# A change to a kernel

A Trainium2 kernel in Tile. Each change is traced through the code before it is run; then its result is given, and at the end why.

## The reference

~~~python
import numpy as np
import jax
import jax.numpy as jnp
def _softmax(x, axis=-1):
    return jax.nn.softmax(x, axis=axis)
def _gelu(x):
    return jax.nn.gelu(x, approximate=True)
def _silu(x):
    return jax.nn.silu(x)
def _sigmoid(x):
    return jax.nn.sigmoid(x)
def _layernorm(x, axis=-1, eps=1e-05):
    m = jnp.mean(x, axis=axis, keepdims=True)
    v = jnp.var(x, axis=axis, keepdims=True)
    return (x - m) / jnp.sqrt(v + eps)
def _scatter_add(tgt, idx, src, axis=0):
    return tgt.at[idx].add(src)
def _segment_sum(src, seg, n):
    return jax.ops.segment_sum(src, seg, n)
kernel_name = 'mk_cond_resid_d1_seqx_r2_4806c4'
def setup_inputs(seed: int=0):
    np.random.seed(seed)
    _w = jnp.asarray
    def _rec_inputs():
        import jax
        import jax.numpy as jnp
        _rk = jax.random.key(seed)
        x = 0.000341 + 1 * jax.random.normal(jax.random.fold_in(_rk, 1), (4, 1024, 512), jnp.float32)
        _lenS = 1024 - jax.random.randint(jax.random.fold_in(_rk, 7), (4,), 0, max(1, 1024 // 4) + 1, jnp.int32)
        _lenS2 = 1024 - jax.random.randint(jax.random.fold_in(_rk, 8), (4,), 0, max(1, 1024 // 4) + 1, jnp.int32)
        cond_512 = -0.003599 + 1.01223 * jax.random.normal(jax.random.fold_in(_rk, 11), (4, 256), jnp.float32)
        return (x, cond_512)
    x, cond_512 = _rec_inputs()
    def _L0_cond_setup():
        import jax, jax.numpy as jnp
        import numpy as np
        B, L, D = (8, 1024, 512)
        key = jax.random.key(seed)
        k0, k1, k2, k3 = jax.random.split(key, 4)
        hidden0 = jax.random.normal(k0, (B, D // 2), dtype=jnp.float32)
        hidden1 = jax.random.normal(k1, (B, D // 2), dtype=jnp.float32)
        x = jax.random.normal(k2, (B, L, D), dtype=jnp.float32)
        W = jax.random.normal(k3, (3 * D, D), dtype=jnp.float32) * (1.0 / np.sqrt(3 * D))
        b = jnp.zeros((D,), dtype=jnp.float32)
        return {'hidden0': hidden0, 'hidden1': hidden1, 'x': x, 'W': W, 'b': b}
    _L0_cond_all = _L0_cond_setup()
    _L0_cond_in = {k: v for k, v in _L0_cond_all.items() if k in ('W', 'b')}
    del _L0_cond_all
    return {'x': x, 'cond_512': cond_512, 'L0_cond_W': _L0_cond_in['W'], 'L0_cond_b': _L0_cond_in['b']}
def reference(x, cond_512, L0_cond_W, L0_cond_b):
    import jax
    import jax.numpy as jnp
    def _L0_cond_ref(hidden0, hidden1, x, W, b):
        import jax, jax.numpy as jnp
        import numpy as np
        B, L, D = (8, 1024, 512)
        hidden = jnp.concatenate([hidden0, hidden1], axis=-1)
        x_mean = jnp.mean(x, axis=1, keepdims=True)
        ones_L = jnp.ones((1, L, 1), dtype=x.dtype)
        fused = jnp.concatenate([x, x_mean * ones_L, hidden[:, None, :] * ones_L], axis=-1)
        relation = jax.nn.relu(jnp.einsum('bld,do->blo', fused, W) + b)
        return relation
    x = x + _L0_cond_ref(cond_512, cond_512, x, L0_cond_W, L0_cond_b)
    return x
_drawn_inputs = setup_inputs
def setup_inputs(seed=0):
    import zlib
    import numpy as np
    out = dict(_drawn_inputs(seed))
    spreads = {'L0_cond_b': (0.0, 0.1)}
    factors = {}
    for name, (base, spread) in spreads.items():
        noise = np.random.default_rng([zlib.crc32(name.encode()), seed]).standard_normal(out[name].shape)
        drawn = base * np.exp(spread * noise) if base else spread * noise
        out[name] = jnp.asarray(drawn.astype(out[name].dtype))
    for name, factor in factors.items():
        out[name] = (out[name] * factor).astype(out[name].dtype)
    return out
~~~

## The kernel

This version passes the check below.

~~~python
from contextlib import ExitStack
import random
import concourse.bass as bass
import concourse.tile as tile
from concourse import mybir
from concourse.masks import make_identity
from concourse._compat import with_exitstack
F32 = mybir.dt.float32
F32R = mybir.dt.float32r
BF16 = mybir.dt.bfloat16
AF = mybir.ActivationFunctionType
ALU = mybir.AluOpType
AX = mybir.AxisListType
PSUM = bass.MemoryType.PSUM
class Plan:
    HAND = 0.06
    PATIENCE = 0.08
    IDLE = 4.0
    ISSUE, LAND = 1.0, 0.8
    LAG, LAG_FROM, LAG_TO = 1.0, 28.0, 60.0
    LANES = 8
    CASES = ({"stretch": 1.1, "jitter": 0.15, "late": 0.8}, {"jitter": 0.1, "late": -0.6})
    FREE = {"pe": 3.0, "sp": 0.75, "act": 2.25, "dve": 1.3, "pool": 3.5}
    def __init__(self):
        self.tasks = {}
    def add(self, key, options, deps, emit, due=None, pipe=None, soft=()):
        assert key not in self.tasks, key
        self.tasks[key] = (options, list(deps), emit, due, pipe, list(soft))
    def prepare(self):
        keys = list(self.tasks)
        number = {k: n for n, k in enumerate(keys)}
        self.keys = keys
        self.options = [
            [(e.rstrip("!"), e == "pool" or e.endswith("!"), *t) for e, t in self.tasks[k][0].items()] for k in keys
        ]
        self.deps = [[number[d] for d in self.tasks[k][1]] for k in keys]
        self.soft = [[number[d] for d in self.tasks[k][5]] for k in keys]
        self.pipe = [self.tasks[k][4] for k in keys]
        self.users = [[] for _ in keys]
        later = [[] for _ in keys]
        for n in range(len(keys)):
            for d in self.deps[n]:
                self.users[d].append(n)
            for d in self.soft[n]:
                later[d].append(n)
        self.next = [u + v for u, v in zip(self.users, later)]
        self.left = [len(d) + len(v) for d, v in zip(self.deps, self.soft)]
        order, left = [], list(self.left)
        ready = [n for n, v in enumerate(left) if not v]
        while ready:
            n = ready.pop()
            order.append(n)
            for u in self.next[n]:
                left[u] -= 1
                if not left[u]:
                    ready.append(u)
        assert len(order) == len(keys), [keys[n] for n, v in enumerate(left) if v][:10]
        self.due = [0.0] * len(keys)
        for n in reversed(order):
            due, pipe = self.tasks[keys[n]][3], self.pipe[n]
            took = min(o[3] for o in self.options[n]) + (self.ISSUE + self.LAND + pipe if pipe else 0.0)
            v = [self.due[u] - took - self.HAND for u in self.users[n]] + [self.due[u] - 0.01 for u in later[n]]
            self.due[n] = min(v + ([due] if due is not None else []) or [1e3])
    def schedule(self, rank, weight=0.5, lean=None, jitter=0.0, stretch=1.0, late=0.0, order=None):
        rng = random.Random(1)
        free, pipe_free, landed = dict(self.FREE), 0.0, []
        lock, other = {"dve": 0.0, "pool": 0.0}, {"dve": "pool", "pool": "dve"}
        N = len(self.keys)
        left, end, by = list(self.left), [0.0] * N, [None] * N
        cause, last, last_pipe = [None] * N, {}, None
        ready, log = {}, []
        deps, hand = self.deps, self.HAND
        def arrival(n):
            found = []
            for o in self.options[n]:
                t, e = 0.0, o[0]
                for d in deps[n]:
                    v = end[d] if by[d] == e else end[d] + hand
                    if v > t:
                        t = v
                found.append((t, *o))
            return found
        if order is None:
            for n, v in enumerate(left):
                if not v:
                    ready[n] = arrival(n)
        for step in range(N):
            if order is None:
                could, first = [], None
                for n, found in ready.items():
                    best = None
                    for k, (t, e, locked, occ, lat) in enumerate(found):
                        s = free[e]
                        if t > s:
                            s = t
                        if locked and lock[other[e]] > s:
                            s = lock[other[e]]
                        v = s + lat + (lean[n] if k and lean else 0.0)
                        if best is None or v < best[0]:
                            best = (v, s, e, locked, occ, t, s + lat)
                    c = (best[1], rank[n], n, best)
                    could.append(c)
                    if first is None or c < first:
                        first = c
                engine = first[3][2]
                until = first[0] + max(self.PATIENCE, weight * first[3][4])
                s, _, n, (_, _, e, locked, occ, t, done) = min(
                    (c for c in could if c[3][2] == engine and c[0] <= until),
                    key=lambda c: (c[1] + self.IDLE * (c[0] - first[0]), c[0]),
                )
                del ready[n]
            else:
                e, n = order[step]
                t, e, locked, occ, lat = next(o for o in arrival(n) if o[1] == e)
                s = max(t, free[e], lock[other[e]] if locked else 0.0)
                more = 1.0 + jitter * rng.random() if e != "pe" else 1.0
                occ *= more
                done = s + lat * more
            free[e] = s + occ
            if locked:
                lock[e] = s + occ
            cause[n] = ("engine", last.get(e)) if s > t + 1e-6 else (
                "dep", max(deps[n], key=lambda d: end[d] + (hand if by[d] != e else 0.0)) if deps[n] else None)
            last[e] = n
            log.append((s, e, n))
            by[n] = e
            if self.pipe[n] is not None:
                if len(landed) >= self.LANES and landed[-self.LANES] > s:
                    s = landed[-self.LANES]
                    free[e] = s + occ
                    cause[n] = ("pipe", last_pipe)
                held = self.pipe[n] * stretch + (late if last_pipe is None else 0.0)
                if pipe_free > s + self.ISSUE and last_pipe is not None:
                    cause[n] = ("pipe", last_pipe)
                pipe_free = max(s + self.ISSUE, pipe_free) + held
                last_pipe = n
                done = pipe_free + self.LAND + (self.LAG if self.LAG_FROM < pipe_free < self.LAG_TO else 0.0)
                landed.append(done)
                by[n] = "dma"
            end[n] = done
            if order is None:
                for u in self.next[n]:
                    left[u] -= 1
                    if not left[u]:
                        ready[u] = arrival(u)
        self.end, self.cause, self.by = end, cause, by
        return max(end), log
    def search(self, rounds, seed=0, weight=0.5):
        rng = random.Random(seed)
        def state(rank, lean):
            makespan, log = self.schedule(rank, weight, lean)
            kept = self.end, self.cause, self.by
            order = [(e, n) for _, e, n in log]
            late = [self.schedule(None, order=order, **case)[0] for case in self.CASES]
            return [(makespan + sum(late)) / (1 + len(late)), rank, lean, log, *kept, makespan]
        now = found = state(list(self.due), [0.0] * len(self.due))
        for turn in range(rounds):
            heat = 0.25 * (1.0 - turn / rounds)
            rank, lean, end, cause, by = list(now[1]), list(now[2]), now[4], now[5], now[6]
            if rng.random() < 0.5:
                n = max(range(len(end)), key=lambda n: end[n])
                far, share = rng.choice((0.3, 1.0, 3.0)), rng.choice((0.1, 0.4, 0.8))
                while n is not None:
                    why, d = cause[n]
                    if why != "dep" and by[n] != "pe" and rng.random() < share:
                        rank[n] -= far * rng.random()
                        if d is not None and rng.random() < 0.3:
                            rank[d] += far * rng.random()
                    n = d
            else:
                far, share = rng.choice((0.5, 1.5, 4.0)), rng.choice((0.01, 0.05, 0.2))
                a = rng.uniform(0.0, 90.0)
                b = a + rng.choice((10.0, 30.0, 100.0))
                for n in range(len(rank)):
                    if a < end[n] < b and rng.random() < share:
                        rank[n] += far * rng.uniform(-1, 1)
                        if len(self.options[n]) > 1 and rng.random() < 0.5:
                            lean[n] = rng.choice((-1.5, -0.5, 0.0, 0.5, 1.5))
            new = state(rank, lean)
            if new[0] <= now[0] + heat * rng.random():
                now = new
                if new[0] < found[0]:
                    found = new
        return found[0], found[3], found[7]
@with_exitstack
def kernel_body(
    ctx: ExitStack,
    tc: tile.TileContext,
    x: bass.AP,
    cond: bass.AP,
    W: bass.AP,
    b: bass.AP,
    out: bass.AP,
):
    nc = tc.nc
    B, L, D = x.shape
    H = cond.shape[1]
    P = 128
    Q = 32
    NQ = P // Q
    J = D // P
    KH = H // P
    NK = L // P
    NT = B * NK
    LAST = NT - 1
    HALF = D // 2
    G = 4
    S_BUFS = 14
    O_BANKS = 5
    Z_BUFS = 3
    X_BUFS = 5
    O_BUFS = 12
    N_WARM = 5
    PARK = 8
    ALONE = NT - 2
    FOLD = (1,2,3)
    FINE = 4
    ROUNDS, SEED, WEIGHT = 2500, 1, 0.5
    const = ctx.enter_context(tc.tile_pool(name="const", bufs=1))
    xpool = ctx.enter_context(tc.tile_pool(name="xpool", bufs=X_BUFS))
    zpool = ctx.enter_context(tc.tile_pool(name="zpool", bufs=Z_BUFS))
    spool = ctx.enter_context(tc.tile_pool(name="spool", bufs=S_BUFS))
    small = ctx.enter_context(tc.tile_pool(name="small", bufs=2))
    opool = ctx.enter_context(tc.tile_pool(name="opool", bufs=O_BUFS))
    ps_o = ctx.enter_context(tc.tile_pool(name="ps_o", bufs=O_BANKS, space=PSUM))
    ps_x = ctx.enter_context(tc.tile_pool(name="ps_x", bufs=2, space=PSUM))
    ps_b = ctx.enter_context(tc.tile_pool(name="ps_b", bufs=1, space=PSUM))
    ctx.enter_context(tc.manual_schedule())
    plan = Plan()
    nc_of = {"pe": nc.tensor, "dve": nc.vector, "act": nc.scalar, "pool": nc.gpsimd, "sp": nc.sync}
    xv = x.rearrange("r (k p) d -> r p k d", p=P)
    ov = out.rearrange("r (k p) d -> r p k d", p=P)
    zv = x.rearrange("r (n t) (i d) -> r i t n d", t=Q, i=NQ)
    Wv = W.rearrange("(s p j) o -> s p j o", p=P, j=J)
    warm = const.tile([P, 512], BF16, name="warm")
    nc.vector.memset(warm, 0.0)
    one = const.tile([P, 1], F32, name="one")
    nc.vector.memset(one, 1.0)
    table_warm = const.tile([P, 1], F32, name="table_warm")
    nc.scalar.activation(table_warm, one, AF.Relu)
    ident = const.tile([P, P], F32, name="ident")
    make_identity(nc, ident)
    sums = const.tile([P, B, J, 4], F32, name="sums")
    nc.vector.memset(sums, 0.0)
    pw = ps_b.tile([P, 512], F32, tag="b", name="pw")
    def fill():
        nc.tensor.matmul(pw, lhsT=warm[:, :P], rhs=warm, start=True, stop=True)
    for _ in range(N_WARM):
        fill()
    b_sb = const.tile([P, D], F32, name="b_sb")
    nc.gpsimd.memset(b_sb, 0.0)
    ones32 = const.tile([P, P], F32, name="ones32")
    nc.gpsimd.memset(ones32, 1.0 / L)
    ones = const.tile([P, P], F32R, name="ones")
    nc.gpsimd.tensor_copy(ones, ones32)
    units = [(0, 0, 1), (0, 1, 1), (0, 2, 2), (0, 4, 4)]
    units += [(r, k, G) for r in range(1, B) for k in range(0, NK, G)]
    BY_PE = (0, 1, 2, 3)
    unit_of = {(r, k0 + i): u for u, (r, k0, n) in enumerate(units) for i in range(n)}
    first_tile = [r * NK + k0 for r, k0, n in units]
    units_of_row = [[u for u, v in enumerate(units) if v[0] == r] for r in range(B)]
    by_z = [u for u in range(len(units)) if u not in BY_PE]
    pieces = []
    for u, (r, k0, n) in enumerate(units):
        pieces += [(u, tuple(range(J)))] if n == 1 else [(u, (j,)) for j in range(J)]
    piece_of = {(u, j): c for c, (u, js) in enumerate(pieces) for j in js}
    def in_sbuf(c):
        u, js = pieces[c]
        return u not in BY_PE and js[0] % 2 == 1
    def made(t, j):
        if t < FINE:
            return [("product", t, j, n) for n in range(3)]
        return [("product", t, j)] + ([("product", t, j, "right")] if t == LAST else [])
    xs, zs, w_src = {}, {}, {}
    w_mean = const.tile([P, J, D], F32, name="w_mean")
    c_sb = const.tile([B, H], F32, name="c_sb")
    def load_x(g, i=0, n=G):
        r, k = divmod(g * G, NK)
        if not i:
            xs[g] = xpool.tile([P, G, D], F32, tag="x", name=f"x{g}")
        nc.sync.dma_start(out=xs[g][:, i : i + n], in_=xv[r, :, k + i : k + i + n, :])
    def x_tile(t):
        return xs[t // G][:, t % G, :]
    def x_here(t):
        return ("x", 0, min(t, 2)) if t < G else ("x", t // G, 0)
    def load_z(u, i):
        r, k0, n = units[u]
        if not i:
            zs[u] = zpool.tile([P, G * NQ, P], F32, tag="z", name=f"z{u}")
        i = (0, 2, 1, 3)[i]
        nc.sync.dma_start(
            out=zs[u][i * Q : (i + 1) * Q, : n * NQ],
            in_=zv[r, i, :, k0 * NQ : (k0 + n) * NQ, :],
        )
    def load_w(j):
        if not j:
            w_src["x"] = xpool.tile([P, J, D], F32, tag="x", name="w_x")
        nc.sync.dma_start(out=w_src["x"][:, j, :], in_=Wv[0, :, j])
    def load_cond():
        w_src["cond"] = xpool.tile([P, 2, KH, D], F32, tag="x", name="w_cond")
        nc.sync.dma_start(
            out=w_src["cond"], in_=W[2 * D : 3 * D].rearrange("(s h p) o -> p s h o", p=P, h=KH)
        )
    SP = {"sp": (0.42, 0.42)}
    MB = 2.66
    first_loads = [
        (("x", 0, 0), 0.8, lambda e: load_x(0, 0, 1)),
        (("w", 0), 1.5, lambda e: load_w(0)),
        (("x", 0, 1), 1.0, lambda e: load_x(0, 1, 1)),
        (("w", 1), 0.9, lambda e: load_w(1)),
        (("w", 2), 0.7, lambda e: load_w(2)),
        (("w", 3), 0.7, lambda e: load_w(3)),
        (("x", 0, 2), 1.6, lambda e: load_x(0, 2, 2)),
        (("c",), 0.05, lambda e: nc.sync.dma_start(out=c_sb, in_=cond)),
        (("b",), 0.05, lambda e: nc.sync.dma_start(out=b_sb[0:1, :], in_=b.rearrange("(o d) -> o d", o=1))),
        (("x", 1, 0), MB, lambda e: load_x(1)),
    ]
    chain = []
    for key, cost, emit in first_loads:
        plan.add(key, SP, [], emit, pipe=cost, soft=chain)
        chain = [key]
    after_first = chain
    plan.add(("w_cond",), SP, [], lambda e: load_cond(), pipe=3.1, soft=[("z", by_z[0], NQ - 1)])
    plan.add(("w_mean",), SP, [], lambda e: nc.sync.dma_start(out=w_mean, in_=Wv[1]), pipe=3.1, soft=[("w_cond",)])
    chain = after_first
    for n, u in enumerate(by_z):
        for i in range(NQ):
            deps = []
            if n >= Z_BUFS:
                deps = [("turn", c) for c in range(len(pieces)) if pieces[c][0] == by_z[n - Z_BUFS]]
            plan.add(("z", u, i), SP, deps, lambda e, u=u, i=i: load_z(u, i), pipe=MB / 2 * units[u][2] / G,
                     soft=chain)
            chain = [("z", u, i)] + ([("w_mean",)] if not n and i == NQ - 1 else [])
    x_slots = [0, "w", "cond"] + list(range(1, NT // G))
    chain = [("w_mean",)]
    for n, g in list(enumerate(x_slots))[4:]:
        deps = []
        if n >= X_BUFS:
            v = x_slots[n - X_BUFS]
            deps = ([("w_hi", j) for j in range(J)] + [("w_lo", j) for j in range(J)] if v == "w" else
                    [("add_cond", k) for k in range(KH)] if v == "cond" else
                    [("finished", v * G + i) for i in range(G)])
        plan.add(("x", g, 0), SP, deps, lambda e, g=g: load_x(g), pipe=MB, soft=chain)
        chain = [("x", g, 0)]
    w_hi = const.tile([P, J, D], F32R, name="w_hi")
    w_lo = const.tile([P, J, D], F32R, name="w_lo")
    def split_w_hi(e, j):
        if e == "act":
            nc.scalar.activation(w_hi[:, j, :], w_src["x"][:, j, :], AF.Copy)
        else:
            nc.vector.tensor_copy(w_hi[:, j, :], w_src["x"][:, j, :])
    def split_w_lo(e, j):
        nc_of[e].tensor_tensor(
            w_lo[:, j, :], w_src["x"][:, j, :], w_hi[:, j, :].bitcast(F32), ALU.subtract
        )
    for j in range(J):
        plan.add(("w_hi", j), {"act": (0.54, 0.63), "dve!": (0.37, 0.43)}, [("w", j)],
                 lambda e, j=j: split_w_hi(e, j))
        plan.add(("w_lo", j), {"dve!": (0.6, 0.69)}, [("w_hi", j)],
                 lambda e, j=j: split_w_lo(e, j))
    hi, lo, xT = {}, {}, {}
    def turn(c):
        u, js = pieces[c]
        n = units[u][2]
        if in_sbuf(c):
            v = xT[c] = spool.tile([P, G * P], F32, tag="xs", bufs=2, name=f"xT{c}")
        else:
            v = xT[c] = ps_x.tile([P, G * P], F32, tag="x", name=f"xT{c}")
        if u in BY_PE:
            for i in range(n):
                x_t = x_tile(first_tile[u] + i).rearrange("p (a j) -> p j a", j=J)
                for m, j in enumerate(js):
                    nc.tensor.transpose(v[:, (m * n + i) * P : (m * n + i + 1) * P], x_t[:, j], ident)
        else:
            nc.vector.transpose(
                v[:, : n * P].rearrange("p (n t) -> p n t", t=Q),
                zs[u].rearrange("p n (a j) -> p n j a", j=J)[:, : n * NQ, js[0], :],
            )
    def split_hi(c):
        u, js = pieces[c]
        r, m = units[u][0], units[u][2] * len(js) * P
        s = units_of_row[r].index(u)
        hi[c] = spool.tile([P, G * P], F32R, tag="hi", name=f"hi{c}")
        lo[c] = spool.tile([P, G * P], F32R, tag="lo", name=f"lo{c}")
        nc.scalar.activation(
            hi[c][:, :m], xT[c][:, :m], AF.Copy,
            accum_out=sums[:, r, js[0], s : s + 1] if units[u][2] > 1 else None,
        )
    def add_up(c):
        u, js = pieces[c]
        r = units[u][0]
        s = units_of_row[r].index(u)
        v = xT[c][:, : len(js) * P].rearrange("p (j t) -> p j t", t=P)
        nc.vector.tensor_reduce(sums[:, r, js[0] : js[-1] + 1, s], v, AX.X, ALU.add)
    def split_lo(e, c):
        u, js = pieces[c]
        m = units[u][2] * len(js) * P
        nc_of[e].tensor_tensor(
            lo[c][:, :m], xT[c][:, :m], hi[c][:, :m].bitcast(F32), ALU.subtract
        )
    kinds = {True: [], False: []}
    for c, (u, js) in enumerate(pieces):
        r, k0, n = units[u]
        whole = n == 1
        deps = ([x_here(t) for t in range(first_tile[u], first_tile[u] + n)]
                if u in BY_PE else [("z", u, i) for i in range(NQ)])
        same = kinds[in_sbuf(c)]
        if len(same) >= 2:
            deps.append(("lo", same[-2]))
            if units[pieces[same[-2]][0]][2] == 1:
                deps.append(("sum", same[-2]))
        same.append(c)
        w = n * len(js)
        plan.add(("turn", c), {"pe": (0.12 * w, 0.12 * w + 0.17)} if u in BY_PE else {"dve": (1.1, 1.13)}, deps,
                 lambda e, c=c: turn(c), soft=[("turn", c - 1)] if c else [])
        deps = [("turn", c)]
        if c >= S_BUFS:
            v, js_v = pieces[c - S_BUFS]
            deps += [d for i in range(units[v][2]) for j in js_v for d in made(first_tile[v] + i, j)]
        a = 0.07 + 0.1055 * w + (0.0 if whole else 0.2) + (0.05 if in_sbuf(c) else 0.0)
        plan.add(("hi", c), {"act": (a, a + 0.09)}, deps,
                 lambda e, c=c: split_hi(c), soft=[("hi", c - 1)] if c else [])
        a = 0.13 + 0.12 * w
        plan.add(("lo", c), {"pool": (1.25, 1.3)} if in_sbuf(c) else {"dve": (a, a + 0.06)}, [("hi", c)],
                 lambda e, c=c: split_lo(e, c), soft=[("w_lo", 0)] if c == 1 else [])
        if whole:
            plan.add(("sum", c), {"dve": (0.09 + 0.14 * w, 0.14 + 0.14 * w)}, [("turn", c)], lambda e, c=c: add_up(c),
                     soft=[("w_lo", 0)])
    wc = const.tile([P, KH, D], F32, name="wc")
    cT = const.tile([P, KH, B], F32, name="cT")
    acc, halves, his, los, totals, biases, pbs = {}, {}, {}, {}, {}, {}, {}
    def turn_cond():
        pbs["c"] = ps_b.tile([P, 512], F32, tag="b", name="pt")
        for h in range(KH):
            nc.tensor.transpose(
                pbs["c"][:, h * B : (h + 1) * B], c_sb[:, h * P : (h + 1) * P], ident[:B, :B]
            )
    def copy_cond():
        nc.vector.tensor_scalar(
            cT, pbs["c"][:, : KH * B].rearrange("p (h b) -> p h b", h=KH), float(L), None, ALU.mult
        )
    def add_cond(k):
        nc.gpsimd.tensor_tensor(wc[:, k], w_src["cond"][:, 0, k], w_src["cond"][:, 1, k], ALU.add)
    def cond_term(r, k):
        nc.vector.scalar_tensor_tensor(acc[r], wc[:, k], cT[:, k, r : r + 1], acc[r], ALU.mult, ALU.add)
    def total(r):
        totals[r] = small.tile([P, J], F32, tag="tot", name=f"tot{r}")
        nc.vector.tensor_reduce(totals[r], sums[:, r], AX.X, ALU.add)
    def acc_start(r):
        acc[r] = ps_b.tile([P, D], F32, tag="b", name=f"acc{r}")
        nc.scalar.activation(acc[r], b_sb, AF.Copy, scale=float(L))
    def mean_term(r, j):
        nc.vector.scalar_tensor_tensor(
            acc[r], w_mean[:, j, :], totals[r][:, j : j + 1], acc[r], ALU.mult, ALU.add
        )
    def acc_hi(r):
        his[r] = small.tile([P, D], F32R, tag="acc_hi", bufs=1, name=f"acc_hi{r}")
        nc.scalar.activation(his[r], acc[r], AF.Copy)
    def acc_lo(r):
        los[r] = small.tile([P, D], F32R, tag="acc_lo", bufs=1, name=f"acc_lo{r}")
        nc.vector.tensor_tensor(los[r], acc[r], his[r].bitcast(F32), ALU.subtract)
    def half(r):
        halves[r] = small.tile([P // 2, D], F32, tag="half", bufs=1, name=f"half{r}")
        nc.scalar.activation(halves[r], acc[r][P // 2 :], AF.Copy)
    def fold(r):
        nc.vector.tensor_tensor(acc[r][: P // 2], acc[r][: P // 2], halves[r], ALU.add)
    def folded_hi(r):
        his[r] = small.tile([P, D], F32R, tag="acc_hi", bufs=1, name=f"acc_hi{r}")
        nc.scalar.activation(his[r][: P // 2], acc[r][: P // 2], AF.Copy)
    def folded_lo(r):
        nc.vector.tensor_tensor(
            his[r][P // 2 :], acc[r][: P // 2], his[r][: P // 2].bitcast(F32), ALU.subtract
        )
    def bias_product(r):
        pbs[r] = ps_b.tile([P, D], F32, tag="b", name=f"pb{r}")
        parts = (his[r],) if r in FOLD else (his[r], los[r])
        for n, v in enumerate(parts):
            nc.tensor.matmul(pbs[r], lhsT=ones, rhs=v, start=not n, stop=n == len(parts) - 1)
    def bias_copy(r):
        biases[r] = small.tile([P, D], F32, tag="bias", name=f"bias{r}")
        nc.scalar.activation(biases[r], pbs[r], AF.Copy)
    plan.add(("cT_pe",), {"pe": (0.15, 0.3)}, [("c",)], lambda e: turn_cond(), soft=made(0, J - 1))
    plan.add(("cT",), {"dve": (0.07, 0.1)}, [("cT_pe",)], lambda e: copy_cond())
    for k in range(KH):
        plan.add(("add_cond", k), {"pool": (1.25, 1.3)}, [("w_cond",)], lambda e, k=k: add_cond(k))
    for r in range(B):
        deps = [("sum" if units[u][2] == 1 else "hi", c) for c, (u, js) in enumerate(pieces) if units[u][0] == r]
        plan.add(("total", r), {"dve": (0.1, 0.15)}, deps, lambda e, r=r: total(r),
                 soft=[("mean", r - 1, J - 1)] if r else [])
        plan.add(("acc_start", r), {"act": (0.54, 0.63)}, [("bias", r - 1)] if r else [("b",), ("cT",)],
                 lambda e, r=r: acc_start(r))
        done = [("acc_start", r)]
        for k in range(KH):
            plan.add(("cond_term", r, k), {"dve": (0.74, 0.8)}, done + [("add_cond", k), ("cT",)],
                     lambda e, r=r, k=k: cond_term(r, k))
            done = [("cond_term", r, k)]
        done += [("total", r), ("w_mean",)]
        for j in range(J):
            plan.add(("mean", r, j), {"dve": (0.74, 0.8)}, done, lambda e, r=r, j=j: mean_term(r, j))
            done = [("mean", r, j)]
        if r in FOLD:
            plan.add(("half", r), {"act": (0.49, 0.58)}, done, lambda e, r=r: half(r))
            plan.add(("fold", r), {"dve": (0.6, 0.66)}, [("half", r)], lambda e, r=r: fold(r))
            plan.add(("acc_hi", r), {"act": (0.54, 0.63)}, [("fold", r)], lambda e, r=r: folded_hi(r))
            plan.add(("acc_lo", r), {"dve": (0.6, 0.66)}, [("acc_hi", r)], lambda e, r=r: folded_lo(r))
        else:
            plan.add(("acc_hi", r), {"act": (0.54, 0.63)}, done, lambda e, r=r: acc_hi(r))
            plan.add(("acc_lo", r), {"dve": (0.6, 0.66)}, [("acc_hi", r)], lambda e, r=r: acc_lo(r))
        a = 0.235 if r in FOLD else 0.47
        plan.add(("pb", r), {"pe": (a, a + 0.17)}, [("acc_lo", r)], lambda e, r=r: bias_product(r))
        plan.add(("bias", r), {"act": (0.49, 0.58)}, [("pb", r)], lambda e, r=r: bias_copy(r))
    pos, outs, issued = {}, {}, {}
    passes = ((0, 0), (1, 0), (0, 1))
    def operands(t, j, n):
        r, k = divmod(t, NK)
        u = unit_of[r, k]
        p = piece_of[u, j]
        c = pieces[p][1].index(j) * units[u][2] + k - units[u][1]
        return (hi, lo)[passes[n][0]][p][:, c * P : (c + 1) * P], (w_hi, w_lo)[passes[n][1]][:, j]
    def bank(t, h=None):
        if (t, h) not in pos:
            pos[t, h] = ps_o.tile([P, D], F32, tag="po", name=f"po{t}_{h}")
        return pos[t, h]
    def columns(h):
        return slice(0, D) if h is None else slice(h * HALF, (h + 1) * HALF)
    def preload(h):
        for n, v in enumerate((his,) if B - 1 in FOLD else (his, los)):
            nc.tensor.matmul(bank(LAST, h)[:, :HALF], lhsT=ones, rhs=v[B - 1][:, columns(h)], start=not n, stop=False)
    def product(t, j, ns=(0, 1, 2), h=None):
        v = bank(t, h)
        for n in ns:
            a, m = operands(t, j, n)
            m = m[:, columns(h)]
            i = issued[t, h] = issued.get((t, h), 0) + 1
            nc.tensor.matmul(
                v[:, : m.shape[-1]], lhsT=a, rhs=m, start=(t < LAST and i == 1),
                stop=(i == 3 * J),
            )
    def o_tile(t):
        if t not in outs:
            outs[t] = opool.tile([P, D], F32, tag="o", name=f"o{t}")
        return outs[t]
    def keep(t):
        nc.scalar.activation(o_tile(t), bank(t), AF.Copy)
    def add_bias(e, t):
        o = o_tile(t)
        nc_of[e].tensor_tensor(o, o if t < PARK else bank(t), biases[t // NK], ALU.add)
    def relu(t):
        nc.scalar.activation(outs[t], outs[t], AF.Relu)
    def add_x(e, t):
        nc_of[e].tensor_tensor(outs[t], outs[t], x_tile(t), ALU.add)
    def relu_add_x(t, h=None):
        d = columns(h)
        v = outs[t] if t < LAST else bank(t, h)[:, :HALF]
        nc.vector.scalar_tensor_tensor(o_tile(t)[:, d], v, 0.0, x_tile(t)[:, d], ALU.max, ALU.add)
    def store(t, h=None):
        r, k = divmod(t, NK)
        d = columns(h)
        nc.sync.dma_start(out=ov[r, :, k, d], in_=outs[t][:, d])
    MM = 0.2345
    STEP = 3 * MM
    def due(t, j, n=0, h=0):
        return 6.5 + (t * J + j) * STEP + n * MM + h * J * STEP / 2
    for t in range(NT):
        r, k = divmod(t, NK)
        u = unit_of[r, k]
        for h in (0, 1) if t == LAST else (None,):
            first = [("freed", t - O_BANKS + (h or 0))] if t >= O_BANKS else []
            chain = made(t, J - 1)[:1] if h else made(t - 1, 0)[:1] if t else []
            if t == LAST:
                plan.add(("preload", h), {"pe": (0.118, 0.29) if B - 1 in FOLD else (0.235, 0.4)},
                         first + [("acc_lo", B - 1)],
                         lambda e, h=h: preload(h), soft=chain)
                first, chain = [], [("preload", h)]
            for j in range(J):
                c = piece_of[u, j]
                if t < FINE:
                    need = ([("hi", c), ("w_hi", j)], [("lo", c), ("w_hi", j)], [("hi", c), ("w_lo", j)])
                    for n in range(3):
                        plan.add(("product", t, j, n), {"pe": (MM, MM + 0.17)},
                                 need[n] + (first if j + n == 0 else []),
                                 lambda e, t=t, j=j, n=n: product(t, j, (n,)), due=due(t, j, n),
                                 soft=[("product", t, 0, 0)] if j + n else chain)
                    continue
                key = ("product", t, j) + (("right",) if h else ())
                cost = STEP if h is None else STEP / 2
                plan.add(key, {"pe": (cost, cost + 0.17)},
                         [("hi", c), ("lo", c), ("w_hi", j), ("w_lo", j)] + (first if not j else []),
                         lambda e, t=t, j=j, h=h: product(t, j, h=h), due=due(t, j, 0, h or 0),
                         soft=[key[:2] + (0,) + key[3:]] if j else chain)
    for t in range(NT):
        r, k = divmod(t, NK)
        room = [("stored", t - O_BUFS)] if t >= O_BUFS else []
        chain = [("freed", t - 1)] if t else []
        done = [d for j in range(J) for d in made(t, j)]
        if t == LAST:
            for h in (0, 1):
                deps = [d for d in done if (len(d) > 3) == bool(h)] + [x_here(t)] + (room if not h else [])
                plan.add(("finished", t, h), {"dve": (0.4, 0.42)}, deps, lambda e, t=t, h=h: relu_add_x(t, h),
                         due=due(t, J, 0, h), soft=[("finished", t, 0)] if h else chain)
                plan.add(("stored", t, h), SP, [("finished", t, h)], lambda e, t=t, h=h: store(t, h), pipe=MB / 8)
            continue
        if t < PARK:
            plan.add(("freed", t), {"act": (0.49, 0.58)}, done + room, lambda e, t=t: keep(t), soft=chain)
            plan.add(("biased", t), {"pool": (1.25, 1.3)}, [("freed", t), ("bias", r)],
                     lambda e, t=t: add_bias(e, t))
        elif t < ALONE:
            plan.add(("freed", t), {"dve": (0.6, 0.66)}, done + room + [("bias", r)],
                     lambda e, t=t: add_bias(e, t), soft=chain)
        else:
            plan.add(("freed", t), {"dve": (0.6, 0.66)}, done + room + [("bias", r)],
                     lambda e, t=t: add_bias(e, t), soft=chain)
            plan.add(("finished", t), {"dve!": (0.74, 0.8)}, [("freed", t), x_here(t)],
                     lambda e, t=t: relu_add_x(t), due=due(t + 1, 2))
        if t < ALONE:
            plan.add(("relu", t), {"act": (0.54, 0.63)}, [("biased" if t < PARK else "freed", t)],
                     lambda e, t=t: relu(t))
            plan.add(("finished", t), {"pool": (1.25, 1.3)} | ({"dve!": (0.62, 0.68)} if t >= NT - 6 else {}),
                     [("relu", t), x_here(t)],
                     lambda e, t=t: add_x(e, t),
                     due=due(t + (14 if t < PARK else 4), J))
        plan.add(("stored", t), SP, [("finished", t)], lambda e, t=t: store(t),
                 pipe=MB / 4, due=due(t + (17 if t < PARK else 7), J))
    plan.prepare()
    value, log, makespan = plan.search(ROUNDS, SEED, WEIGHT)
    pe_free, opened = 99.0, True
    for s, e, n in log:
        key = plan.keys[n]
        opened = opened and key[0] != "cT_pe"
        if e == "pe":
            if opened and s - pe_free > 0.35:
                for _ in range(int((s - pe_free - 0.1) / 0.43)):
                    fill()
            pe_free = s + plan.tasks[key][0][e][0]
        plan.tasks[key][2](e)
    return plan, (value, makespan), log
_INS = ["x", "cond_512", "L0_cond_W", "L0_cond_b"]
_OUTS = [((4, 1024, 512), "float32")]
def kernel(**inputs):
    import numpy as _np
    import concourse.bacc as _bacc
    import concourse.tile as _tile
    from concourse import mybir as _mybir
    from concourse.bass_utils import run_bass_kernel_spmd as _run
    nc = _bacc.Bacc("TRN2", target_bir_lowering=False, num_devices=1)
    arrays, args = {}, []
    for name in _INS:
        a = _np.ascontiguousarray(inputs[name])
        arrays[f"in_{name}_dram"] = a
        args.append(nc.dram_tensor(f"in_{name}_dram", a.shape, _mybir.dt.from_np(a.dtype), kind="ExternalInput").ap())
    for i, (shape, dtype) in enumerate(_OUTS):
        dt = _mybir.dt.from_np(_np.dtype(dtype))
        args.append(nc.dram_tensor(f"out_{i}_dram", shape, dt, kind="ExternalOutput").ap())
    with _tile.TileContext(nc) as tc:
        kernel_body(tc, *args)
    r = _run(nc, [arrays], core_ids=[0])
    return r.results[0]["out_0_dram"]
~~~

## The check

Each version is built for the chip and then run in the instruction-level simulator with its race detector on. The run must end, and the outputs must be finite and agree with the reference within bounds. A version can fail by a data race, a semaphore race, a deadlock, NaN or inf, wrong values, a read of memory that it has not written, or a refusal by the build. The simulator fills memory that was never written with NaN and refuses most reads of bytes that still belong to an earlier tile. Tile gives a tile its slot at its first write; tiles of one tag take their slots in the order in which the code first writes them, while other ready work may be reordered; a deadlock over slots is found when the kernel is built.

## Change 1, to the kernel above

~~~diff
--- before.py
+++ after.py
@@ -20,7 +20,7 @@
     LAG, LAG_FROM, LAG_TO = 1.0, 28.0, 60.0
     LANES = 8
     CASES = ({"stretch": 1.1, "jitter": 0.15, "late": 0.8}, {"jitter": 0.1, "late": -0.6})
-    FREE = {"pe": 3.0, "sp": 0.75, "act": 2.25, "dve": 1.3, "pool": 3.5}
+    FREE = {"pe": 3.0, "sp": 0.75, "act": 2.7, "dve": 1.3, "pool": 3.5}
     def __init__(self):
         self.tasks = {}
     def add(self, key, options, deps, emit, due=None, pipe=None, soft=()):
@@ -215,7 +215,7 @@
     ALONE = NT - 2
     FOLD = (1,2,3)
     FINE = 4
-    ROUNDS, SEED, WEIGHT = 2500, 1, 0.5
+    ROUNDS, SEED, WEIGHT = 2500, 3, 0.5
     const = ctx.enter_context(tc.tile_pool(name="const", bufs=1))
     xpool = ctx.enter_context(tc.tile_pool(name="xpool", bufs=X_BUFS))
     zpool = ctx.enter_context(tc.tile_pool(name="zpool", bufs=Z_BUFS))
@@ -236,6 +236,8 @@
     nc.vector.memset(warm, 0.0)
     one = const.tile([P, 1], F32, name="one")
     nc.vector.memset(one, 1.0)
+    c_sb = const.tile([B, H], F32, name="c_sb")
+    nc.scalar.dma_start(out=c_sb, in_=cond)
     table_warm = const.tile([P, 1], F32, name="table_warm")
     nc.scalar.activation(table_warm, one, AF.Relu)
     ident = const.tile([P, P], F32, name="ident")
@@ -273,7 +275,6 @@
         return [("product", t, j)] + ([("product", t, j, "right")] if t == LAST else [])
     xs, zs, w_src = {}, {}, {}
     w_mean = const.tile([P, J, D], F32, name="w_mean")
-    c_sb = const.tile([B, H], F32, name="c_sb")
     def load_x(g, i=0, n=G):
         r, k = divmod(g * G, NK)
         if not i:
@@ -305,15 +306,14 @@
     MB = 2.66
     first_loads = [
         (("x", 0, 0), 0.8, lambda e: load_x(0, 0, 1)),
-        (("w", 0), 1.5, lambda e: load_w(0)),
-        (("x", 0, 1), 1.0, lambda e: load_x(0, 1, 1)),
-        (("w", 1), 0.9, lambda e: load_w(1)),
+        (("w", 0), 2.1, lambda e: load_w(0)),
+        (("x", 0, 1), 0.7, lambda e: load_x(0, 1, 1)),
+        (("w", 1), 0.68, lambda e: load_w(1)),
         (("w", 2), 0.7, lambda e: load_w(2)),
         (("w", 3), 0.7, lambda e: load_w(3)),
-        (("x", 0, 2), 1.6, lambda e: load_x(0, 2, 2)),
-        (("c",), 0.05, lambda e: nc.sync.dma_start(out=c_sb, in_=cond)),
+        (("x", 0, 2), 1.37, lambda e: load_x(0, 2, 2)),
         (("b",), 0.05, lambda e: nc.sync.dma_start(out=b_sb[0:1, :], in_=b.rearrange("(o d) -> o d", o=1))),
-        (("x", 1, 0), MB, lambda e: load_x(1)),
+        (("x", 1, 0), 2.95, lambda e: load_x(1)),
     ]
     chain = []
     for key, cost, emit in first_loads:
@@ -411,7 +411,7 @@
                 deps.append(("sum", same[-2]))
         same.append(c)
         w = n * len(js)
-        plan.add(("turn", c), {"pe": (0.12 * w, 0.12 * w + 0.17)} if u in BY_PE else {"dve": (1.1, 1.13)}, deps,
+        plan.add(("turn", c), {"pe": (0.12 * w, 0.12 * w + 0.17) if u else (0.85, 1.0)} if u in BY_PE else {"dve": (1.1, 1.13)}, deps,
                  lambda e, c=c: turn(c), soft=[("turn", c - 1)] if c else [])
         deps = [("turn", c)]
         if c >= S_BUFS:
@@ -425,10 +425,10 @@
                  lambda e, c=c: split_lo(e, c), soft=[("w_lo", 0)] if c == 1 else [])
         if whole:
             plan.add(("sum", c), {"dve": (0.09 + 0.14 * w, 0.14 + 0.14 * w)}, [("turn", c)], lambda e, c=c: add_up(c),
-                     soft=[("w_lo", 0)])
+                     soft=[("w_lo", 1)])
     wc = const.tile([P, KH, D], F32, name="wc")
     cT = const.tile([P, KH, B], F32, name="cT")
-    acc, halves, his, los, totals, biases, pbs = {}, {}, {}, {}, {}, {}, {}
+    acc, halves, his, los, totals, terms, biases, conds, pbs = {}, {}, {}, {}, {}, {}, {}, {}, {}
     def turn_cond():
         pbs["c"] = ps_b.tile([P, 512], F32, tag="b", name="pt")
         for h in range(KH):
@@ -441,14 +441,19 @@
         )
     def add_cond(k):
         nc.gpsimd.tensor_tensor(wc[:, k], w_src["cond"][:, 0, k], w_src["cond"][:, 1, k], ALU.add)
-    def cond_term(r, k):
-        nc.vector.scalar_tensor_tensor(acc[r], wc[:, k], cT[:, k, r : r + 1], acc[r], ALU.mult, ALU.add)
+    def weigh(r, k):
+        terms[r, k] = small.tile([P, D], F32, tag="term", bufs=3, name=f"term{r}_{k}")
+        nc.scalar.activation(terms[r, k], wc[:, k], AF.Copy, scale=cT[:, k, r : r + 1])
+    def add_term(r, k):
+        if not k:
+            conds[r] = small.tile([P, D], F32, tag="cond", name=f"cond{r}")
+        nc.gpsimd.tensor_tensor(conds[r], conds[r] if k else b_sb, terms[r, k], ALU.add)
     def total(r):
         totals[r] = small.tile([P, J], F32, tag="tot", name=f"tot{r}")
         nc.vector.tensor_reduce(totals[r], sums[:, r], AX.X, ALU.add)
     def acc_start(r):
         acc[r] = ps_b.tile([P, D], F32, tag="b", name=f"acc{r}")
-        nc.scalar.activation(acc[r], b_sb, AF.Copy, scale=float(L))
+        nc.scalar.activation(acc[r], conds[r], AF.Copy)
     def mean_term(r, j):
         nc.vector.scalar_tensor_tensor(
             acc[r], w_mean[:, j, :], totals[r][:, j : j + 1], acc[r], ALU.mult, ALU.add
@@ -479,22 +484,32 @@
     def bias_copy(r):
         biases[r] = small.tile([P, D], F32, tag="bias", name=f"bias{r}")
         nc.scalar.activation(biases[r], pbs[r], AF.Copy)
-    plan.add(("cT_pe",), {"pe": (0.15, 0.3)}, [("c",)], lambda e: turn_cond(), soft=made(0, J - 1))
+    plan.add(("b_scaled",), {"pool": (1.0, 1.05)}, [("b",)],
+             lambda e: nc.gpsimd.tensor_scalar(b_sb, b_sb, float(L), None, ALU.mult))
+    plan.add(("cT_pe",), {"pe": (0.15, 0.3)}, [], lambda e: turn_cond(), soft=[("turn", 0)])
     plan.add(("cT",), {"dve": (0.07, 0.1)}, [("cT_pe",)], lambda e: copy_cond())
     for k in range(KH):
         plan.add(("add_cond", k), {"pool": (1.25, 1.3)}, [("w_cond",)], lambda e, k=k: add_cond(k))
+    w_done = []
     for r in range(B):
+        prev = []
+        for k in range(KH):
+            deps = [("add_cond", k), ("cT",)]
+            if len(w_done) >= 3:
+                deps.append(w_done[-3])
+            plan.add(("weigh", r, k), {"act": (0.68, 0.74)}, deps, lambda e, r=r, k=k: weigh(r, k),
+                     soft=[("weigh",) + w_done[-1][1:]] if w_done else [])
+            deps = [("weigh", r, k)] + (prev if k else [("b_scaled",)] + ([("acc_start", r - 2)] if r >= 2 else []))
+            plan.add(("term", r, k), {"pool": (1.25, 1.3)}, deps, lambda e, r=r, k=k: add_term(r, k),
+                     soft=w_done[-1:])
+            prev = [("term", r, k)]
+            w_done.append(("term", r, k))
         deps = [("sum" if units[u][2] == 1 else "hi", c) for c, (u, js) in enumerate(pieces) if units[u][0] == r]
         plan.add(("total", r), {"dve": (0.1, 0.15)}, deps, lambda e, r=r: total(r),
                  soft=[("mean", r - 1, J - 1)] if r else [])
-        plan.add(("acc_start", r), {"act": (0.54, 0.63)}, [("bias", r - 1)] if r else [("b",), ("cT",)],
+        plan.add(("acc_start", r), {"act": (0.54, 0.63)}, prev + ([("bias", r - 1)] if r else [("cT",)]),
                  lambda e, r=r: acc_start(r))
-        done = [("acc_start", r)]
-        for k in range(KH):
-            plan.add(("cond_term", r, k), {"dve": (0.74, 0.8)}, done + [("add_cond", k), ("cT",)],
-                     lambda e, r=r, k=k: cond_term(r, k))
-            done = [("cond_term", r, k)]
-        done += [("total", r), ("w_mean",)]
+        done = [("acc_start", r), ("total", r), ("w_mean",)]
         for j in range(J):
             plan.add(("mean", r, j), {"dve": (0.74, 0.8)}, done, lambda e, r=r, j=j: mean_term(r, j))
             done = [("mean", r, j)]
@@ -580,7 +595,7 @@
                         plan.add(("product", t, j, n), {"pe": (MM, MM + 0.17)},
                                  need[n] + (first if j + n == 0 else []),
                                  lambda e, t=t, j=j, n=n: product(t, j, (n,)), due=due(t, j, n),
-                                 soft=[("product", t, 0, 0)] if j + n else chain)
+                                 soft=[("product", t, 0, 0)] if j + n else chain if t else [("cT_pe",)])
                     continue
                 key = ("product", t, j) + (("right",) if h else ())
                 cost = STEP if h is None else STEP / 2
@@ -626,7 +641,7 @@
     pe_free, opened = 99.0, True
     for s, e, n in log:
         key = plan.keys[n]
-        opened = opened and key[0] != "cT_pe"
+        opened = opened and key[0] != "product"
         if e == "pe":
             if opened and s - pe_free > 0.35:
                 for _ in range(int((s - pe_free - 0.1) / 0.43)):
~~~

### Trace

1. Hunks, in order.
- `FREE` for act goes 2.25 to 2.7 and the seed 1 to 3: only planned order moves.
- `c_sb` moves up and is loaded by `nc.scalar.dma_start`; plan key `("c",)` goes.
- Load costs change, and the turn of unit 0 costs (0.85, 1.0): planning only.
- `sum` is soft after `("w_lo", 1)`.
- `cond_term` on DVE is replaced by `weigh` (ACT, tag `term`, bufs=3) and `add_term` (Pool, tag `cond`, bufs=2); `acc_start` copies `conds[r]`.
- `b_scaled` multiplies `b_sb` by L in place on Pool.
- `cT_pe` is soft after `("turn", 0)`; product (0,0,0) is soft after `cT_pe`.
- The filler gate closes at the first `product` instead of at `cT_pe`; it touches `pw` in tag `b`, one PSUM bank.

2. Values. Before, acc was L·b_sb plus wc[k]·cT[k,r] for k = 0, 1. Now `b_scaled` makes L·b_sb, term(r,0) gives conds = b_sb + terms[r,0], and term(r,1) adds terms[r,1]. `weigh` uses `scale=cT[:, k, r : r + 1]`, and cT already carries `float(L)`. The `ones` product divides by L. The sum is the same. Rows 1 to 127 of `b_sb` stay zero from the memset.

3. Is `b_sb` scaled once and in time? `b_scaled` depends on `("b",)`; every k=0 term lists `("b_scaled",)`, and k=1 depends on k=0. `acc_start` no longer reads `b_sb`. One scaling, before every reader.

4. Operand legality. `weigh` reads SBUF `wc` and a [128,1] fp32 pointer scale, which the Trainium skill's ScalarE page allows for scale. `add_term` has three SBUF operands, and so has `b_scaled`; no GpSimd instruction touches PSUM. `acc_start` writes fp32 to PSUM from ACT, a 4-byte dtype. The ACT queue can issue a plain DMA, and cond and `c_sb` are both [4,256] fp32. This closes.

5. Slots of `term`. Entries run n = 2r + k. weigh 0, 1, 2 need no slot back; weigh 3 (r=1,k=1) depends on `w_done[-3]`, term 0, the reader of slot 0. weigh 7 depends on term 4. The soft links keep weigh and term in order of n. No slot is requested before its reader is emitted.

6. Slots of `cond`. conds[0] and conds[1] are free; conds[2] is first written by term(2,0), which depends on `acc_start` 0, the last reader of conds[0]. conds[3] waits on `acc_start` 1. term(r,1) rewrites the same tile. Closed.

7. SBUF bytes per partition. const about 34,944 with small tiles rounded to 128; xpool 5×8192 = 40,960; zpool 3×8192 = 24,576; spool 28,672+28,672+4,096 = 61,440; small: acc_hi, acc_lo, half 6,144, bias 4,096, tot 256, term 6,144, cond 4,096, in all 20,736; opool 12×2048 = 24,576. Total 207,232. Usable is about 212,800, so about 5,600 remain. It fits. PSUM stays at 5+2+1 banks.

8. Plan keys and cycles. `("c",)` was listed only by `cT_pe`, now with empty deps. The c_sb read by `turn_cond` follows the DMA emitted before the plan, so Tile orders it. `sum` 0 waits for w_lo 1, which needs w_hi 1 and load w 1; turn 2 needs `sum` 0; nothing in that chain needs turn 2. `cT_pe` needs turn 0, and product (0,0,0) needs `cT_pe`: no cycle. acc_start r needs term(r,1), and term(r,0) needs only acc_start r−2.

9. The tag `b` bank. `pw` holds it first, then `pt`, acc0, pb0, acc1. cT reads `pt` before acc_start 0, and bias r−1 precedes acc r. One access is left: `fill()` writes `pw`. Can a fill be emitted after `pt` has been requested? The old gate closed at `cT_pe`, so it could not. The new gate stays open until a product. If a fill came after `turn_cond`, `pt` would wait for the release of `pw`, whose last accessor sits behind `cT_pe` on PE: a deadlock.

10. Running the planner's start. SP is free at 0.75: x(0,0) lands at 1.75+0.8+0.8 = 3.35; w 0 leaves the pipe at 4.65 and lands at 5.45; x(0,1) lands at 6.15. Turn 0 starts at 3.41, and since `pe_free` is 99.0 no fill precedes it; it occupies PE until 4.26. `cT_pe` then starts at 4.26 with no gap and ends its occupancy at 4.41. So no fill precedes it either.

11. Next PE candidates. hi 0 runs on ACT from 4.47 and is done at 5.05; lo 0 holds DVE from 5.11 to 5.72. w_hi 0 can start on ACT at 5.51 and finish at 6.14, or on DVE from 5.72 and finish at 6.15. Product (0,0,0) can start at about 6.20. Turn 1 needs x(0,1): 6.15+0.06 = 6.21. Were turn 1 taken first, the gap of 1.80 would emit int(1.7/0.43) = 3 fills after `pt`, the deadlock of step 9. If the product is first, the gate closes before the test and no fill is emitted at all.

12. Which is first? The two starts lie within 0.01, so the key c[1] + 4·(start difference) is ruled by rank. Initial ranks: the product has due 6.5; turn 1 works back from product (1,0,0) at 9.31 through lo and hi to about 7.5. The product wins by about one unit. The search shifts ranks randomly over 2500 rounds, and the stored order follows the best state found, so the page cannot settle this fully. The early loads leave PE idle time, so the cost barely prefers either order.

13. Remaining places. Emission follows the topological log, so each engine's queue agrees with the dependencies. `add_cond` still frees the `w_cond` slot. `totals` and `mean` retain their order.

14. Weighing. Values, slots, space and operands all close. The riskiest access is `fill()` on `pw` after `turn_cond`; it is closed by `opened = opened and key[0] != "product"` only when product (0,0,0) precedes turn 1, which the due times favour. A pass is forecast, with a build deadlock as the alternative.

Verdict before the run: it passes the check (chance of passing: 66 in 100).

### Result

The version deadlocked.

~~~text
DeadlockException: Deadlock detected!
Tile pt_133 (needed by I-134, InstMatmult from kernel.py::435) is waiting for a slot of tag 'b' of pool 'ps_b' (bufs=1); all of that tag's slots are held by pw_99.
Tile z7_365 (needed by I-366, InstDMACopy from kernel.py::292) is waiting for a slot of tag 'z' of pool 'zpool' (bufs=3); all of that tag's slots are held by z4_139, z5_187, z6_263.
If the tiles on a line above must be live at the same time, raise bufs= for their tag or give some of them another tag.
  line 669, in kernel: with _tile.TileContext(nc) as tc:
~~~

## Trying a fix

Step 9 names this deadlock, and step 11 works out the fills after `cT_pe`. In the message `pt_133` (I-134) waits for tag `b`, whose one slot `pw_99` holds: a `fill()` emitted after `turn_cond`. The `z7_365` line (I-366) likely follows from it: the turns that free `z4_139` queue on DVE behind the blocked `cT`. A repair must close the gate at `cT_pe`.

~~~diff
--- before.py
+++ after.py
@@ -642,5 +642,5 @@
     for s, e, n in log:
         key = plan.keys[n]
-        opened = opened and key[0] != "product"
+        opened = opened and key[0] not in ("cT_pe", "product")
         if e == "pe":
             if opened and s - pe_free > 0.35:
~~~

The gate is tested before the filler loop, so no `fill()` can follow or directly precede `turn_cond`; `pw` then has its last access before `pt` is written, whatever ranks the search finds. No tile, slot or byte is added, and the planned order stays. The z turns can run once `cT` does. What remains is a fault hidden behind the deadlock, such as the new `weigh` and `add_term` path, whose slots and values close in steps 2 to 6. Chance of passing: 88 in 100.

The patched version passed the check.

The run confirms that closing the gate at `cT_pe` removes both waits; the patched version was not run on a chip. The patch cures the fault and gives up the fillers that the change wanted between `cT_pe` and the first product. "A repair must close the gate" is too strong: a slot for `pt` apart from `pw` would also break the wait, though the 5+2+1 banks already fill PSUM. The name `"product"` is redundant, as the first product already follows `cT_pe`.

## Why change 1 failed

The rule that decides is Tile's: a slot passes to the next tile of its tag only after every accessor of the tile that holds it. With `bufs=1` a `fill()` behind `turn_cond` on PE is an accessor of `pw` that can never be reached. The starting kernel shut the gate at `cT_pe` itself, whatever order was planned. The deadlock of the first run and the pass with the gate restored both bear this out.

On a chip. The build stops while the instructions are being ordered, so no program exists and nothing reaches a chip.

The trace in hindsight. Step 9 named the exact mechanism and pair, and step 11 counted the fills correctly. The false turn is to rest the forecast on step 12's "The product wins by about one unit", carried into step 14 as "which the due times favour": that holds for the initial ranks only. The 7.5 of step 12 is right, but its starting point is not: `lo` 1 first feeds product (1,0,1), due at 9.55, and not product (1,0,0) at 9.31. Worked back from 9.55 through `lo` (0.67), `hi` (0.58) and its own 0.65 with 0.06 each, the due of turn 1 is about 7.47. The lead over 6.5 is about 1.0. `search` can shift a rank by as much as 4.0 in a single one of its 2500 rounds, so initial rank does not settle the order when the two starts lie 0.01 apart. Apart from the deadlock, step 4 miscounts: `b_scaled` has two SBUF tensor operands, its output and one input, and not three; its conclusion that no GpSimd instruction touches PSUM holds.

What was missing was an edge: nothing in the code makes product (0,0,0) precede turn 1. Step 14 called the access "closed" by a condition that step 12 had left to a random search. The change of seed and costs, which step 1 dismissed as only planned order, could therefore matter.

To carry over. When a gate on filler writes moves past another tile's request for the same `bufs=1` tag, look for a dependency edge that forbids a filler in between. If only a searched order keeps it out, count the hazard as open.
